# Graph network layer with normalisation, edge attention, softmax aggregation and node update

A Trainium2 kernel in raw Bass, and a series of changes to it. Each change is traced through the code, then its result is given.

The kernel first normalises the node features and, in batches of four 128-row tiles, multiplies them into two node tables, `p_tab` and `q_tab`, in DRAM. It then walks the edges in groups of up to 20 tiles: Pool gathers rows of `p_tab`, the tensor engine adds the edge and window terms through one-hot matrices, and the activation and vector engines form the gated values and the attention logits. A running maximum rescales a window of `acc` before a weighted sum is added into it, and a slower branch recomputes the edge sums when a group's destinations do not fit the window. A last pass over the batches rescales the sums, applies the update network and stores the result. All five engines run their own streams with two-slot buffers, and counted semaphores attached to the producing instructions order them.

## The inputs

The reference program's inputs, by name, type and shape:

~~~text
x: float32 [6250, 64]
src: int32 [206250]
dst: int32 [206250]
edge_attr_32: float32 [206250, 32]
L0_gnn_W1: float32 [160, 64]
L0_gnn_b1: float32 [64]
L0_gnn_W2: float32 [64, 64]
L0_gnn_b2: float32 [64]
L0_gnn_Wa1: float32 [160, 64]
L0_gnn_ba1: float32 [64]
L0_gnn_Wa2: float32 [64, 1]
L0_gnn_ba2: float32 [1]
L0_gnn_Wu1: float32 [128, 64]
L0_gnn_bu1: float32 [64]
L0_gnn_Wu2: float32 [64, 64]
L0_gnn_bu2: float32 [64]
~~~

## The kernel

This version passes the check below. Parts that the changes do not touch are left out, as marked.

~~~python
import concourse.bass as bass
from concourse import mybir
from contextlib import ExitStack
F32 = mybir.dt.float32
BF16 = mybir.dt.bfloat16
I32 = mybir.dt.int32
ALU = mybir.AluOpType
ACT = mybir.ActivationFunctionType
AX = mybir.AxisListType
def build(nc, x, src, dst, ef, W1, b1, W2, b2, Wa1, ba1, Wa2, ba2, Wu1, bu1, Wu2, bu2, out):
    N, D = x.shape
    E, DE = ef.shape
    U = W2.shape[0]
    P = 128
    H2 = 2 * U
    TG = 20
    GE = TG * P
    NG = -(-E // GE)
    LAST = NG - 1
    TQ = 4
    NQ = TG // TQ
    TL = -(-(E - LAST * GE) // (TQ * P)) * TQ
    DUP = LAST * GE + TL * P - E
    WIN = P - DE
    NT = -(-N // P)
    NP = NT * P
    LT = N - (NT - 1) * P
    NBT = 4
    NB = NT // NBT
    assert NT == NB * NBT + 1 and H2 == P and DE * TQ == P and NG % 2 == 1 and NB % 2 == 0
    HALVES = [(0, 6 * NBT), (6 * NBT, NT)]
    EPS = 1e-5
    LOW = -3.0e38
    p_tab = nc.dram_tensor("p_tab", (N, H2), F32).ap()
    q_tab = nc.dram_tensor("q_tab", (N, H2), F32).ap()
    ctx = ExitStack()
    with ctx:
        def sb(name, shape, dt=F32):
            return ctx.enter_context(nc.sbuf_tensor(name, shape, dt))
        def sem(name):
            return ctx.enter_context(nc.semaphore(name))
        def flat(t):
            return t[:].rearrange("p a b -> p (a b)")
# ... lines 44 to 114 left out
        bank = [ctx.enter_context(nc.psum_tensor(f"bank{i}", [P, 512], F32)) for i in range(6)]
        ps_prep = ctx.enter_context(nc.psum_tensor("ps_prep", [P, 1024], F32))
# ... lines 117 to 161 left out
        ext_ok, g_acc0, g_dve, g_silu, g_rel = sem("ext_ok"), sem("g_acc0"), sem("g_dve"), sem("g_silu"), sem("g_rel")
        def wait(eng, s, n):
            if not (isinstance(n, int) and n <= 0):
                eng.wait_ge(s, n)
        def groups(eng, body):
            body(0, 0)
            body(1, 1)
            with eng.Fori(1, LAST // 2 - 1) as pair:
                body(pair * 2, 0)
                body(pair * 2 + 1, 1)
            body(LAST - 2, 0)
            body(LAST - 1, 1)
            body(LAST, 0)
        def batches(eng, body):
            body(0, 0, NBT)
            body(1, 1, NBT)
            with eng.Fori(1, NB // 2 - 1) as pair:
                body(pair * 2, 0, NBT)
                body(pair * 2 + 1, 1, NBT)
            body(NB - 2, 0, NBT)
            body(NB - 1, 1, NBT)
            body(NB, 0, 1)
        def is_last(g):
            return isinstance(g, int) and g == LAST
        def following(g):
            return tuple(g + k if not isinstance(g, int) or g + k <= LAST else None for k in (1, 2))
        def tiles(g):
            return TL if is_last(g) else TG
        def edge0(g):
            return E - TL * P if is_last(g) else g * GE
        def per(a, g, n):
            return (g - a) * (n // 2) + n
        def stored(eng, st):
            eng.wait_ge(st[0], 16 * (NB // 2 + 1))
            eng.wait_ge(st[1], 16 * (NB // 2))
        def nodes_of(b, ahead):
            if not isinstance(b, int) or b + ahead < NB:
                return NBT
            return 1 if b + ahead == NB else 0
        def parts(t, q):
            return t[:, q * TQ:(q + 1) * TQ, :]
        def load_src(eng, g, a, s):
            e0, T = edge0(g), tiles(g)
            eng.dma_start(src_i[:, a, 0:T], src[bass.ds(e0, T * P)].rearrange("(p t) -> p t", t=T)).then_inc(s, 16)
        def load_edges(eng, g, a, s):
            e0, T = edge0(g), tiles(g)
            eng.dma_start(dst_i[:, a, 0:T], dst[bass.ds(e0, T * P)].rearrange("(p t) -> p t", t=T)).then_inc(s, 16)
            eng.dma_start(ef_sb[:, a, 0:T * DE], ef[bass.ds(e0, T * P), :].rearrange("(p t) f -> p (t f)", t=T)).then_inc(s, 16)
# ... lines 210 to 213 left out
        WS = 16 * (2 * 2 + 9)
        block = ctx.enter_context(nc.Block())
        @block.sync
        def _(sp):
            h0, h1 = HALVES[0][1], HALVES[1][1]
            sp.dma_start(x_sb[:, 0:h0, :], x_t[:, 0:h0, :]).then_inc(x_ld[0], 16)
            sp.dma_start(x_sb[:, h0:h1 - 1, :], x_t[:, h0:h1 - 1, :]).then_inc(x_ld[1], 16)
            sp.wait_ge(zeroed, 1)
            sp.dma_start(x_sb[0:LT, NT - 1, :], x[(NT - 1) * P:N, :]).then_inc(x_ld[1], 16)
            with nc.allow_non_contiguous_dma(reason="one dst of each group"):
                sp.dma_start(first_i[:, 0:LAST], dst[0:LAST * GE].rearrange("(a g e) -> a g e", a=1, e=GE)[:, :, 0]).then_inc(first_ld, 16)
            sp.dma_start(first_i[:, LAST:NG], dst[E - TL * P:E - TL * P + 1][None, :]).then_inc(first_ld, 16)
            for a in range(2):
                sp.dma_start(q_win[WIN:P, a, 0:U], W1[2 * D:2 * D + DE, :]).then_inc(w_ld2, 16)
                sp.dma_start(q_win[WIN:P, a, U:H2], Wa1[2 * D:2 * D + DE, :]).then_inc(w_ld2, 16)
            def load_group(g, a):
                wait(sp, prep_done, g - 1)
                load_edges(sp, g, a, ld[a])
                if not (isinstance(g, int) and g < 2):
                    sp.wait_ge(gath[a][NQ - 1], per(a, g - 2, 16 * TQ))
                load_src(sp, g, a, src_ld[a])
            load_group(0, 0)
            load_group(1, 1)
            def store_rows(tab, tab_t, rows, rows_ok, st):
                def store(b, a, nt):
                    sp.wait_ge(rows_ok, b + 1)
                    if nt > 1:
                        sp.dma_start(tab_t[:, bass.ds(b * NBT, NBT), :], rows[:, a, :, :]).then_inc(st[a], 16)
                    else:
                        sp.dma_start(tab[(NT - 1) * P:N, :], rows[0:LT, a, 0, :]).then_inc(st[a], 16)
                return store
            batches(sp, store_rows(p_tab, p_t, pr, p_ok, p_st))
            batches(sp, store_rows(q_tab, q_t, qr, q_ok, q_st))
            groups(sp, lambda g, a: None if isinstance(g, int) and g < 2 else load_group(g, a))
            def store_out(b, a, nt):
                sp.wait_ge(y_ok, b + 1)
                if nt > 1:
                    sp.dma_start(out_t[:, bass.ds(b * NBT, NBT), :], y[:, a, :, :]).then_inc(out_st[a], 16)
                else:
                    sp.dma_start(out[(NT - 1) * P:N, :], y[0:LT, a, 0, :]).then_inc(out_st[a], 16)
            batches(sp, store_out)
            sp.wait_ge(out_st[0], 16 * (NB // 2 + 1))
            sp.wait_ge(out_st[1], 16 * (NB // 2))
        @block.gpsimd
        def _(pool):
            nc.gpsimd.memset(x_sb[:, NT - 1, :], 0.0).then_inc(zeroed, 1)
            nc.gpsimd.memset(ones[:], 1.0).then_inc(const_ok, 1)
            nc.gpsimd.memset(ident[:], 0.0).then_inc(zeroed, 1)
            nc.gpsimd.memset(mask[:], 0.0).then_inc(zeroed, 1)
            nc.gpsimd.iota(iota[:], [[1, P]], base=0, channel_multiplier=0, allow_small_or_imprecise_dtypes=True).then_inc(const_ok, 1)
            nc.gpsimd.iota(row_no[:], [[0, 1]], base=0, channel_multiplier=-1, allow_small_or_imprecise_dtypes=True).then_inc(const_ok, 1)
            pool.wait_ge(zeroed, 3)
            nc.gpsimd.affine_select(out=ident[:], in_=ident[:], compare_op=ALU.not_equal, fill=1.0,
                                    base=0, pattern=[[-1, P]], channel_multiplier=1).then_inc(ident_ok, 1)
            nc.gpsimd.affine_select(out=mask[:], in_=mask[:], compare_op=ALU.is_gt, fill=1.0,
                                    base=DUP, pattern=[[-1, TL]], channel_multiplier=-TL).then_inc(const_ok, 1)
            pool.wait_ge(ident_ok, 1)
            pool.wait_ge(const_ok, 4)
            nc.gpsimd.memset(h_q[D:D + 1, :, :], 1.0).then_inc(const_ok, 1)
            pool.wait_ge(const_ok, 5)
            nc.gpsimd.memset(hT[D:D + 1, :], 1.0).then_inc(const_ok, 1)
            pool.wait_ge(const_ok, 6)
            nc.gpsimd.memset(su[U:U + 1, :, :], 1.0).then_inc(const_ok, 1)
            pool.wait_ge(const_ok, 7)
            nc.gpsimd.memset(acc[:], 0.0).then_inc(low_ok, 1)
            nc.gpsimd.memset(ref[:], LOW).then_inc(low_ok, 1)
            stored(pool, p_st)
            def gather(g, a):
                pool.wait_ge(src_ld[a], per(a, g, 16))
                for q in range(tiles(g) // TQ):
                    if not (isinstance(g, int) and g < 2):
                        pool.wait_ge(z_ok, (g - 2) * NQ + q + 1)
                        pool.sem_inc(turn, 1)
                    for t in range(q * TQ, (q + 1) * TQ):
                        pool.indirect_dma_start(p_rows[:, a, t * H2:(t + 1) * H2], None, p_tab,
                                                bass.IndirectOffsetOnAxis(src_i[:, a, t:t + 1], 0)).then_inc(gath[a][q], 16)
            groups(pool, gather)
            stored(pool, q_st)
            pool.wait_ge(flag_ok, 1)
            misfit = pool.value_load(flag[0:1, 0:1], min_val=0, max_val=1)
            with pool.If(misfit == 1):
                nc.gpsimd.iota(tile0[:], [[P, NT]], base=0, channel_multiplier=0,
                               allow_small_or_imprecise_dtypes=True).then_inc(g_step, 1)
                def gather_all(g):
                    pool.wait_ge(g_start, g + 1)
                    load_src(pool, g, 0, g_ld)
                    load_edges(pool, g, 0, g_ld)
                    pool.wait_ge(g_ld, (g + 1) * 48)
                    pool.sem_inc(turn, 1)
                    for t in range(tiles(g)):
                        pool.indirect_dma_start(p_rows[:, 0, t * H2:(t + 1) * H2], None, p_tab,
                                                bass.IndirectOffsetOnAxis(src_i[:, 0, t:t + 1], 0)).then_inc(g_gath, 16)
                        pool.indirect_dma_start(p_rows[:, 1, t * H2:(t + 1) * H2], None, q_tab,
                                                bass.IndirectOffsetOnAxis(dst_i[:, 0, t:t + 1], 0)).then_inc(g_gath, 16)
# ... lines 308 to 312 left out
        def _(act):
# ... lines 314 to 318 left out
            act.dma_start(w_q[D:D + 1, U:H2], ba1[None, :]).then_inc(w_ld, 16)
            act.dma_start(wa2[:], Wa2.rearrange("a b -> b a").broadcast_to([P, U])).then_inc(w_ld2, 16)
            act.dma_start(ba2c[:], ba2[None, :].broadcast_to([P, 1])).then_inc(w_ld2, 16)
            act.dma_start(w2e[0:U, :], W2).then_inc(w_ld2, 16)
            act.dma_start(w2e[U:U + 1, :], b2[None, :]).then_inc(w_ld2, 16)
# ... lines 324 to 328 left out
            for h, (t0, t1) in enumerate(HALVES):
                act.wait_ge(xc_ok, h + 1)
                nc.scalar.activation(sq[:, t0:t1, :], xc[:, t0:t1, :], ACT.Square).then_inc(sq_ok, 1)
            act.wait_ge(var_ok, len(HALVES))
            nc.scalar.activation(stat[:, 3, :], stat[:, 0, :], ACT.Sqrt).then_inc(std_ok, 1)
            def node_rows(b, a, nt):
                n = nt * P
                act.wait_ge(hT_done, b + 1)
                wait(act, p_done, b - 1)
                nc.scalar.activation(h_p[0:D, a, 0:n], ps_hT[a][0:D, 0:n], ACT.Relu).then_inc(hst_ok, 1)
                nc.scalar.activation(hT[0:D, bass.ds(b * NBT * P, n)], ps_hT[a][0:D, 0:n], ACT.Relu).then_inc(hT_ok, 1)
            batches(act, node_rows)
            def copy_h(b, a, nt):
                wait(act, q_done, b - 1)
                act.sem_inc(turn, 1)
                nc.scalar.activation(h_q[0:D, a, 0:nt * P], hT[0:D, bass.ds(b * NBT * P, nt * P)], ACT.Copy).then_inc(hq_ok, 1)
            def node_units(b, a, nt):
                if nodes_of(b, 1):
                    copy_h(b + 1, 1 - a, nodes_of(b, 1))
                act.wait_ge(uh_done, b + 1)
                act.sem_inc(turn, 1)
                nc.scalar.activation(hT[0:D, bass.ds(b * NBT * P, nt * P)], ps_uh[a][0:U, 0:nt * P], ACT.Copy).then_inc(uh_ok, 1)
            act.wait_ge(hT_ok, NB + 1)
            copy_h(0, 0, NBT)
            batches(act, node_units)
            def window(g, a):
                wait(act, z_done, (g - 1) * NQ)
                node = act.value_load(base_i[0:1, bass.ds(g, 1)], min_val=0, max_val=N - WIN)
                act.dma_start(q_win[0:WIN, a, :], q_tab[bass.ds(node, WIN), :]).then_inc(win_ld[a], 16)
            def copy_efT(dst_a, T):
                for j in range(TQ):
                    last = nc.scalar.copy(comb[WIN:P, dst_a, 0:T * P].rearrange("p (q j e) -> p q j e", j=TQ, e=P)[:, :, j, :],
                                          ps_prep[j * DE:(j + 1) * DE, 0:T * DE].rearrange("p (q e) -> p q e", e=P))
                return last
            def copy_relT(g, a):
                act.wait_ge(prep_done, g + 1)
                wait(act, row_done, g * NQ)
                nc.scalar.copy(relT[0:tiles(g), :], ps_relT[0:tiles(g), :]).then_inc(relT_ok, 1)
            def one_hots(g, a, qs):
                qs = [q for q in qs if q < tiles(g) // TQ]
                for q in qs:
                    bank_q = ps_row[(q + a) % 2][0:WIN, :]
                    act.wait_ge(row_done, g * NQ + q + 1)
                    nc.scalar.activation(bank_q, bank_q, ACT.Abs, bias=row_no[0:WIN, :]).then_inc(abs_ok, 1)
                for q in qs:
                    act.wait_ge(abs_ok, g * NQ + q + 1)
                    nc.scalar.activation(comb[0:WIN, a, q * 512:(q + 1) * 512], ps_row[(q + a) % 2][0:WIN, :], ACT.Relu,
                                         scale=-1.0, bias=ones[0:WIN, 0:1]).then_inc(comb_ok, 1)
            stored(act, q_st)
            act.wait_ge(base_ok, 1)
            act.wait_ge(const_ok, 7)
            window(0, 0)
            copy_relT(0, 0)
# ... lines 382 to 385 left out
            def group(g, a):
# ... lines 387 to 389 left out
                for q in range(tiles(g) // TQ):
                    act.wait_ge(z_ok, g * NQ + q + 1)
                    nc.scalar.activation(parts(th, q), parts(z, q), ACT.Tanh, scale=0.5).then_inc(th_ok, 1)
                    if nxt is not None:
                        if q == 0:
                            copy_efT(1 - a, tiles(nxt)).then_inc(efT_ok, 1)
                        else:
                            one_hots(nxt, 1 - a, ([0, 1], [2, 3], [4], [])[q - 1])
# ... lines 398 to 410 left out
                def group_any(g):
                    act.wait_ge(g_prep, g + 1)
                    copy_efT(0, tiles(g)).then_inc(g_efT, 1)
                    for q in range(tiles(g) // TQ):
                        act.wait_ge(g_zok, g * NQ + q + 1)
                        nc.scalar.activation(parts(th, q), parts(z, q), ACT.Tanh, scale=0.5).then_inc(g_th, 1)
                    act.wait_ge(g_negm, g + 1)
                    nc.scalar.activation(w[:, 0:tiles(g)], lgb[:, 0:tiles(g)], ACT.Exp, bias=neg_max[:, 1:2]).then_inc(g_w, 1)
                    nc.scalar.activation(fade[:, 0:1], neg_max[:, 0:1], ACT.Exp, scale=-1.0, bias=neg_max[:, 1:2]).then_inc(g_w, 1)
                group_any(0)
                with act.Fori(1, LAST) as g:
                    group_any(g)
                group_any(LAST)
            act.wait_ge(sums_ok, 1)
            def fade_ref(b, a, nt):
                c = bass.ds(b * NBT * P, nt * P)
                nc.scalar.activation(ref[:, c], ref[:, c], ACT.Exp, bias=last_neg[0:rows65, :]).then_inc(refx_ok, 1)
            def update(b, a, nt):
                n = nt * P
                act.wait_ge(u_ok, b + 1)
                wait(act, su_ok, b - 1)
                act.sem_inc(turn, 1)
                nc.scalar.activation(thu[:, a, 0:n], hT[0:U, bass.ds(b * NBT * P, n)], ACT.Tanh, scale=0.5).then_inc(thu_ok, 1)
                if nodes_of(b, 2):
                    fade_ref(b + 2, a, nodes_of(b, 2))
            for b in range(2):
                fade_ref(b, b % 2, NBT)
            batches(act, update)
        @block.tensor
        def _(pe):
            pe.wait_ge(ident_ok, 1)
            pe.wait_ge(w_ld, 96)
            def transpose_rows(b, a, nt):
                pe.wait_ge(hn_ok, b + 1)
                wait(pe, hT_ok, b - 1)
                pe.sem_inc(turn, 1)
                for t in range(NBT):
                    last = nc.tensor.transpose(ps_hT[a][0:D, t * P:(t + 1) * P], hn[:, a, t, :], ident[:])
                last.then_inc(hT_done, 1)
            def node_rows(b, a, nt):
                if nodes_of(b, 1):
                    transpose_rows(b + 1, 1 - a, nodes_of(b, 1))
                pe.wait_ge(hst_ok, b + 1)
                wait(pe, p_ok, b - 1)
                for t in range(nt):
                    last = nc.tensor.matmul(ps_p[a][:, t * H2:(t + 1) * H2], h_p[0:D, a, t * P:(t + 1) * P], w_p[:], start=True, stop=True)
                last.then_inc(p_done, 1)
            transpose_rows(0, 0, NBT)
            batches(pe, node_rows)
            pe.wait_ge(const_ok, 7)
            pe.wait_ge(base_ok, 1)
            nc.tensor.matmul(ps_small[:, 0:NG], ones[0:1, :], base_f[:], start=True, stop=True).then_inc(baseB_done, 1)
            pe.wait_ge(w_ld2, WS)
            def node_units(b, a, nt):
                pe.wait_ge(hq_ok, b + 1)
                wait(pe, q_ok, b - 1)
                for t in range(nt):
                    last = nc.tensor.matmul(ps_q[a][:, t * H2:(t + 1) * H2], h_q[:, a, t * P:(t + 1) * P], w_q[:], start=True, stop=True)
                last.then_inc(q_done, 1)
                wait(pe, uh_ok, b - 1)
                nc.tensor.matmul(ps_uh[a][0:U, 0:nt * P], wu1h[:], hT[:, bass.ds(b * NBT * P, nt * P)], start=True, stop=True).then_inc(uh_done, 1)
            batches(pe, node_units)
            pe.wait_ge(baseB_ok, 1)
            pe.wait_ge(sel_ok, 1)
            pe.wait_ge(uh_ok, NB + 1)
            pe.wait_ge(q_ok, NB + 1)
            pe.wait_ge(p_ok, NB + 1)
# ... lines 478 to 482 left out
            def transpose_ef(a, T):
                for q in range(T // TQ):
                    last = nc.tensor.transpose(ps_prep[:, q * P:(q + 1) * P], ef_sb[:, a, q * P:(q + 1) * P], ident[:])
                return last
            def prepare(g, a):
                pe.wait_ge(rel_ok, g + 1)
                pe.wait_ge(ld[a], per(a, g, 32))
                wait(pe, efT_ok, g)
                pe.sem_inc(turn, 1)
                transpose_ef(a, tiles(g))
                nc.tensor.transpose(ps_relT[0:tiles(g), :], rel[:, a, 0:tiles(g)], ident[:]).then_inc(prep_done, 1)
            def spread(g, a, qs):
                T = tiles(g)
                for q in [q for q in qs if q < T // TQ]:
                    if q == 0:
                        pe.wait_ge(relT_ok, g + 1)
                    wait(pe, comb_ok, g * NQ + q - 1)
                    pe.sem_inc(turn, 1)
                    for t in range(q * TQ, (q + 1) * TQ):
                        last = nc.tensor.matmul(ps_row[(q + a) % 2][:, (t % TQ) * P:(t % TQ + 1) * P], sel[0:T, t, :], relT[0:T, :], start=True, stop=True)
                    last.then_inc(row_done, 1)
# ... lines 504 to 506 left out
            prepare(1, 1)
            def zmm(g, a, q):
                if q == 0:
                    pe.wait_ge(efT_ok, g + 1)
                    pe.wait_ge(win_ld[a], per(a, g, 16))
                wait(pe, z_ok, g * NQ + q - 1)
                pe.wait_ge(comb_ok, g * NQ + q + 1)
                for t in range(q * TQ, (q + 1) * TQ):
                    last = nc.tensor.matmul(ps_z[(q + a) % 2][:, (t % TQ) * H2:(t % TQ + 1) * H2], comb[:, a, t * P:(t + 1) * P], q_win[:, a, :],
                                            start=True, stop=True)
                last.then_inc(z_done, 1)
            def sums(g, a, t0, t1):
                T = tiles(g)
                for t in range(t0, min(t1, T)):
                    last = nc.tensor.matmul(ps_part[0:rows65, 0:WIN], v[:, t, :], hot[:, a, t * WIN:(t + 1) * WIN], start=(t == 0), stop=(t == T - 1))
                    if t == T - 1:
                        last.then_inc(part_done, 1)
            def group(g, a):
# ... lines 525 to 531 left out
                    nc.tensor.transpose(ps_small[0:1, P:2 * P], bad[:, 2:3], ident[:]).then_inc(badT_done, 1)
                pe.wait_ge(pmax_ok, g + 1)
                nc.tensor.transpose(ps_small[0:1, 0:P], pmax[:], ident[:]).then_inc(maxT_done, 1)
                if nxt is not None:
                    zmm(nxt, 1 - a, 0)
                    zmm(nxt, 1 - a, 1)
                pe.wait_ge(gmax_ok, g + 1)
                nc.tensor.matmul(ps_small[:, 0:1], ones[0:1, :], gmax[:], start=True, stop=True).then_inc(maxB_done, 1)
                if nxt2 is not None:
                    prepare(nxt2, a)
                if nxt is not None:
                    zmm(nxt, 1 - a, 2)
                pe.wait_ge(v_ok, g + 1)
                pe.wait_ge(hot_ok, g + 1)
                wait(pe, acc_ok, g)
                sums(g, a, 0, TG // 2)
                if nxt is not None and tiles(nxt) > 3 * TQ:
                    zmm(nxt, 1 - a, 3)
                sums(g, a, TG // 2, TG)
            for q in range(4):
                zmm(0, 0, q)
            groups(pe, group)
            pe.wait_ge(flag_ok, 1)
            misfit = pe.value_load(flag[0:1, 0:1], min_val=0, max_val=1)
            with pe.If(misfit == 1):
                def group_any(g):
                    pe.wait_ge(g_ld, (g + 1) * 48)
                    pe.sem_inc(turn, 1)
                    T = tiles(g)
                    transpose_ef(0, T).then_inc(g_prep, 1)
                    pe.wait_ge(g_efT, g + 1)
                    for q in range(T // TQ):
                        wait(pe, g_zok, g * NQ + q - 1)
                        pe.sem_inc(turn, 1)
                        for t in range(q * TQ, (q + 1) * TQ):
# ... lines 567 to 574 left out
                    def tile_sums(i):
                        pe.wait_ge(g_hot, i + 1)
                        for t in range(T):
                            last = nc.tensor.matmul(ps_part[0:rows65, 0:P], v[:, t, :], hot_g[:, t, :], start=(t == 0), stop=(t == T - 1))
                        last.then_inc(g_part, 1)
# ... lines 580 to 589 left out
            def aggregate(b, a, nt):
                pe.wait_ge(scaled_ok, b + 1)
                wait(pe, u_ok, b - 1)
                nc.tensor.matmul(ps_u[a][0:U, 0:nt * P], wws[:], acc[:, bass.ds(b * NBT * P, nt * P)], start=True, stop=True).then_inc(u_done, 1)
            def update(b, a, nt):
                if nodes_of(b, 2):
                    aggregate(b + 2, a, nodes_of(b, 2))
                pe.wait_ge(su_ok, b + 1)
                wait(pe, y_ok, b - 1)
                for t in range(nt):
                    last = nc.tensor.matmul(ps_y[a][:, t * D:(t + 1) * D], su[:, a, t * P:(t + 1) * P], wu2e[:], start=True, stop=True)
                last.then_inc(y_done, 1)
# ... lines 602 to 605 left out
        def _(dve):
            steps = [0]
            def chain(ins):
                steps[0] += 1
                ins.then_inc(dve_step, 1)
                dve.wait_ge(dve_step, steps[0])
            for h, (t0, t1) in enumerate(HALVES):
# ... lines 613 to 615 left out
                chain(nc.vector.tensor_scalar(stat[:, 1, ts], stat[:, 0, ts], 1.0 / D, None, ALU.mult))
                nc.vector.tensor_tensor(xc[:, ts, :], x_sb[:, ts, :], stat[:, 1, ts].unsqueeze(2).broadcast_to(big), ALU.subtract).then_inc(xc_ok, 1)
            for h, (t0, t1) in enumerate(HALVES):
                ts = slice(t0, t1)
# ... lines 620 to 629 left out
            def normalise(b, a, nt):
                wait(dve, hT_done, b - 1)
                ts = bass.ds(b * NBT, nt)
                nc.vector.tensor_tensor(hn[:, a, 0:nt, :], xc[:, ts, :], stat[:, 5, ts].unsqueeze(2).broadcast_to([P, nt, D]), ALU.mult).then_inc(hn_ok, 1)
            def node_rows(b, a, nt):
                if nodes_of(b, 2):
                    normalise(b + 2, a, nodes_of(b, 2))
                dve.wait_ge(p_done, b + 1)
                wait(dve, p_st[a], 8 * (b - a))
                nc.vector.tensor_copy(pr[:, a, 0:nt, :], ps_p[a][:, 0:nt * H2]).then_inc(p_ok, 1)
            dve.wait_ge(rstd_ok, 1)
# ... lines 641 to 648 left out
            chain(nc.vector.tensor_reduce(bad1[:, 0:1], back[:, 0:LAST], AX.X, ALU.max))
            dve.wait_ge(ident_ok, 1)
            nc.vector.tensor_copy(sel[:], ident[0:TG, 0:TG].unsqueeze(2).broadcast_to([TG, TG, P])).then_inc(sel_ok, 1)
            dve.wait_ge(baseB_done, 1)
            nc.vector.tensor_copy(base[:], ps_small[:, 0:NG]).then_inc(baseB_ok, 1)
            def node_units(b, a, nt):
                dve.wait_ge(q_done, b + 1)
                wait(dve, q_st[a], 8 * (b - a))
                nc.vector.tensor_copy(qr[:, a, 0:nt, :], ps_q[a][:, 0:nt * H2]).then_inc(q_ok, 1)
            batches(dve, node_units)
# ... lines 659 to 665 left out
            dve.wait_ge(ww_done, 2)
            nc.vector.tensor_copy(ww[:], ps_ww[0:rows65, 0:U]).then_inc(ww_ok, 1)
            nc.vector.memset(zp[:], 0.0)
            dve.wait_ge(const_ok, 7)
            dve.wait_ge(baseB_ok, 1)
            def window(g, a):
                dve.wait_ge(ld[a], per(a, g, 32))
                T = tiles(g)
                nc.vector.tensor_scalar(rel[:, a, 0:T], dst_i[:, a, 0:T], base[:, bass.ds(g, 1)], None, ALU.subtract).then_inc(rel_ok, 1)
                dve.wait_ge(rel_ok, g + 1)
                nc.vector.tensor_reduce(rel_hi[:, bass.ds(g, 1)], rel[:, a, 0:T], AX.X, ALU.max).then_inc(ext_ok, 1)
                nc.vector.tensor_reduce(rel_lo[:, bass.ds(g, 1)], rel[:, a, 0:T], AX.X, ALU.min).then_inc(ext_ok, 1)
            def one_hots(g, a):
                T = tiles(g)
                nc.vector.tensor_tensor(hot[:, a, 0:T * WIN].rearrange("p (t n) -> p t n", t=T), iota[:, 0:WIN].unsqueeze(1).broadcast_to([P, T, WIN]),
                                        rel[:, a, 0:T].unsqueeze(2).broadcast_to([P, T, WIN]), ALU.is_equal).then_inc(hot_ok, 1)
            def add_part(g, a):
                node = dve.value_load(base_i[0:1, bass.ds(g, 1)], min_val=0, max_val=N - WIN)
                dve.wait_ge(part_done, g + 1)
                win = acc[:, bass.ds(node, WIN)]
                nc.vector.scalar_tensor_tensor(win, win, fade[0:rows65, a:a + 1], ps_part[0:rows65, 0:WIN], ALU.mult, ALU.add).then_inc(acc_ok, 1)
                nc.vector.tensor_scalar(ref[:, bass.ds(node, WIN)], ones[0:rows65, 0:WIN], neg_max[0:rows65, bass.ds(g, 1)], -1.0, ALU.mult, ALU.mult).then_inc(ref_ok, 1)
                nc.vector.scalar_tensor_tensor(zp[:], zp[:], fade[:, a:a + 1], wsum[:, a:a + 1], ALU.mult, ALU.add).then_inc(ref_ok, 1)
            def silu_logits(q, th_sem, th_count, s_sem, base_count):
                dve.wait_ge(th_sem, th_count)
                nc.vector.scalar_tensor_tensor(parts(s2, q), parts(th, q), 1.0, parts(z, q), ALU.add, ALU.mult).then_inc(s_sem, 1)
                dve.wait_ge(s_sem, base_count + 1)
                nc.vector.tensor_tensor(parts(z, q)[:, :, U:H2], parts(s2, q)[:, :, U:H2], wa2h[:].unsqueeze(1).broadcast_to([P, TQ, U]), ALU.mult).then_inc(s_sem, 1)
                dve.wait_ge(s_sem, base_count + 2)
                nc.vector.tensor_reduce(lg[:, q * TQ:(q + 1) * TQ], parts(z, q)[:, :, U:H2], AX.X, ALU.add).then_inc(s_sem, 1)
            def weigh(ws, T, a):
                nc.vector.tensor_reduce(wsum[:, a:a + 1], ws[:, 0:T], AX.X, ALU.add)
                nc.vector.tensor_copy(v[:, 0:T, U:U + 1], ws[:, 0:T].unsqueeze(2))
                return nc.vector.tensor_tensor(v[:, 0:T, 0:U], s2[:, 0:T, 0:U], ws[:, 0:T].unsqueeze(2).broadcast_to([P, T, U]), ALU.mult)
            window(0, 0)
            window(1, 1)
            one_hots(0, 0)
            dve.wait_ge(low_ok, 2)
            def add_rows(g, a, q):
                dve.wait_ge(z_done, g * NQ + q + 1)
                dve.wait_ge(gath[a][q], per(a, g, 16 * TQ))
                nc.vector.tensor_tensor(parts(z, q), ps_z[(q + a) % 2][:].rearrange("p (t u) -> p t u", t=TQ),
                                        p_rows[:, a, q * 512:(q + 1) * 512].rearrange("p (t u) -> p t u", t=TQ), ALU.add).then_inc(z_ok, 1)
            def group(g, a):
                nxt, nxt2 = following(g)
                first = isinstance(g, int) and g == 0
                T = tiles(g)
                for q in range(T // TQ):
                    if q + 1 < T // TQ:
                        add_rows(g, a, q + 1)
                    if q == (2 if nxt2 is not None else 0):
                        if nxt2 is not None:
                            window(nxt2, a)
                        elif nxt is None:
                            dve.wait_ge(ext_ok, 2 * NG)
                            chain(nc.vector.tensor_reduce(bad[:, 0:1], rel_hi[:], AX.X, ALU.max))
                            chain(nc.vector.tensor_reduce(bad[:, 1:2], rel_lo[:], AX.X, ALU.min))
                            chain(nc.vector.tensor_scalar(bad[:, 0:1], bad[:, 0:1], float(1 - WIN), None, ALU.add))
                            nc.vector.scalar_tensor_tensor(bad[:, 2:3], bad[:, 1:2], -1.0, bad[:, 0:1], ALU.mult, ALU.max).then_inc(bad_ok, 1)
                    if q == 0:
                        wait(dve, v_ok, g)
                    silu_logits(q, th_ok, g * NQ + q + 1, s_ok, (g * NQ + q) * 3)
                    if q == 1 and not first:
                        add_part(g - 1, 1 - a)
                    if q == 1:
                        if nxt is None:
                            dve.wait_ge(badT_done, 1)
                            chain(nc.vector.tensor_reduce(bad1[:, 1:2], ps_small[0:1, P:2 * P], AX.X, ALU.max))
                            chain(nc.vector.tensor_tensor(bad1[:, 2:3], bad1[:, 1:2], bad1[:, 0:1], ALU.max))
                            nc.vector.tensor_scalar(flag[:], bad1[:, 2:3], 0.0, None, ALU.is_gt).then_inc(flag_ok, 1)
                dve.wait_ge(s_ok, (g * NQ + T // TQ) * 3)
                nc.vector.tensor_scalar(lgb[:, 0:T], lg[:, 0:T], ba2c[:], None, ALU.add).then_inc(lg_ok, 1)
                dve.wait_ge(lg_ok, g + 1)
                nc.vector.tensor_reduce(pmax[:], lgb[:, 0:T], AX.X, ALU.max).then_inc(pmax_ok, 1)
                if nxt is not None:
                    one_hots(nxt, 1 - a)
                dve.wait_ge(maxT_done, g + 1)
                nc.vector.tensor_reduce(gmax[:], ps_small[0:1, 0:P], AX.X, ALU.max).then_inc(gmax_ok, 1)
                if nxt is not None:
                    add_rows(nxt, 1 - a, 0)
                dve.wait_ge(maxB_done, g + 1)
                nm = neg_max[:, bass.ds(g, 1)]
                if first:
                    nc.vector.tensor_scalar(nm, ps_small[:, 0:1], -1.0, None, ALU.mult).then_inc(negm_ok, 1)
                else:
                    nc.vector.scalar_tensor_tensor(nm, ps_small[:, 0:1], -1.0, neg_max[:, bass.ds(g - 1, 1)], ALU.mult, ALU.min).then_inc(negm_ok, 1)
                dve.wait_ge(w_ok, 2 * g + 2)
                ws = w
                if nxt is None:
                    nc.vector.tensor_tensor(wm[:, 0:T], w[:, 0:T], mask[:], ALU.mult).then_inc(wm_ok, 1)
                    dve.wait_ge(wm_ok, 1)
                    ws = wm
                weigh(ws, T, a).then_inc(v_ok, 1)
            add_rows(0, 0, 0)
            groups(dve, group)
            add_part(LAST, 0)
            dve.wait_ge(ref_ok, 2 * NG)
            nc.vector.tensor_copy(last_neg[:], neg_max[:, LAST:NG]).then_inc(low_ok, 1)
            misfit = dve.value_load(flag[0:1, 0:1], min_val=0, max_val=1)
            with dve.If(misfit == 1):
# ... lines 766 to 771 left out
                def group_any(g):
# ... lines 773 to 775 left out
                    T = tiles(g)
                    def link(ins):
                        k[0] += 1
                        ins.then_inc(g_dve, 1)
                        dve.wait_ge(g_dve, g * per_group + k[0])
# ... lines 781 to 808 left out
                    def tile_sums(i, count):
                        nc.vector.tensor_scalar(rel[:, 1, 0:T], rel[:, 0, 0:T], tile0[:, bass.ds(i, 1)], None, ALU.subtract).then_inc(g_rel, 1)
                        dve.wait_ge(g_rel, count + 1)
                        nc.vector.tensor_tensor(hot_g[:, 0:T, :], iota[:].unsqueeze(1).broadcast_to([P, T, P]),
                                                rel[:, 1, 0:T].unsqueeze(2).broadcast_to([P, T, P]), ALU.is_equal).then_inc(g_hot, 1)
                        dve.wait_ge(g_part, count + 1)
                        cols = acc[:, bass.ds(i * P, P)]
                        nc.vector.tensor_tensor(cols, cols, ps_part[0:rows65, 0:P], ALU.add).then_inc(g_acc, 1)
                        dve.wait_ge(g_acc, count + 1)
# ... lines 818 to 835 left out
            def rescale(b, a, nt):
                dve.wait_ge(refx_ok, b + 1)
                c = bass.ds(b * NBT * P, nt * P)
                nc.vector.tensor_tensor(acc[:, c], acc[:, c], ref[:, c], ALU.mult).then_inc(scaled_ok, 1)
            def whole_u(b, a, nt):
                dve.wait_ge(u_done, b + 1)
                c = bass.ds(b * NBT * P, nt * P)
                nc.vector.tensor_tensor(hT[0:U, c], hT[0:U, c], ps_u[a][0:U, 0:nt * P], ALU.add).then_inc(u_ok, 1)
            def whole_y(b, a, nt):
                dve.wait_ge(y_done, b + 1)
                wait(dve, out_st[a], 8 * (b - a))
                nc.vector.tensor_tensor(y[:, a, 0:nt, :], ps_y[a][:, 0:nt * D].rearrange("p (t d) -> p t d", t=nt),
                                        x_sb[:, bass.ds(b * NBT, nt), :], ALU.add).then_inc(y_ok, 1)
            def update(b, a, nt):
                if nodes_of(b, 2):
                    rescale(b + 2, a, nodes_of(b, 2))
                if nodes_of(b, 1):
                    whole_u(b + 1, 1 - a, nodes_of(b, 1))
                dve.wait_ge(thu_ok, b + 1)
                wait(dve, y_done, b - 1)
                nc.vector.scalar_tensor_tensor(su[0:U, a, 0:nt * P], thu[:, a, 0:nt * P], 1.0, hT[0:U, bass.ds(b * NBT * P, nt * P)],
                                               ALU.add, ALU.mult).then_inc(su_ok, 1)
                if not (isinstance(b, int) and b == 0):
                    whole_y(b - 1, 1 - a, NBT)
# ... lines 860 to 864 left out
_INS = ["x", "src", "dst", "edge_attr_32"] + ["L0_gnn_" + n for n in
        ("W1", "b1", "W2", "b2", "Wa1", "ba1", "Wa2", "ba2", "Wu1", "bu1", "Wu2", "bu2")]
def kernel(**inputs):
# ... lines 868 to 872 left out
    for name in _INS:
        a = np.ascontiguousarray(inputs[name])
        arrays[name] = a
        args.append(nc.dram_tensor(name, a.shape, mybir.dt.from_np(a.dtype), kind="ExternalInput").ap())
    args.append(nc.dram_tensor("out", inputs["x"].shape, F32, kind="ExternalOutput").ap())
# ... lines 878 to 881 left out
~~~

## The check

Each version is built for the chip and then run in the instruction-level simulator with its race detector on. The run must end, and the outputs must be finite and agree with the reference within bounds. A version can fail by a data race (a PSUM bank conflict among them), a semaphore race, a deadlock, NaN or inf, wrong values, a read of memory that it has not written, or a refusal by the build. The simulator fills memory that was never written with NaN and refuses most reads of bytes that still belong to an earlier tile.

## Change 1, to the kernel above

~~~diff
--- before.py
+++ after.py
@@ -267,14 +267,9 @@
                                     base=0, pattern=[[-1, P]], channel_multiplier=1).then_inc(ident_ok, 1)
             nc.gpsimd.affine_select(out=mask[:], in_=mask[:], compare_op=ALU.is_gt, fill=1.0,
                                     base=DUP, pattern=[[-1, TL]], channel_multiplier=-TL).then_inc(const_ok, 1)
-            pool.wait_ge(ident_ok, 1)
-            pool.wait_ge(const_ok, 4)
             nc.gpsimd.memset(h_q[D:D + 1, :, :], 1.0).then_inc(const_ok, 1)
-            pool.wait_ge(const_ok, 5)
             nc.gpsimd.memset(hT[D:D + 1, :], 1.0).then_inc(const_ok, 1)
-            pool.wait_ge(const_ok, 6)
             nc.gpsimd.memset(su[U:U + 1, :, :], 1.0).then_inc(const_ok, 1)
-            pool.wait_ge(const_ok, 7)
             nc.gpsimd.memset(acc[:], 0.0).then_inc(low_ok, 1)
             nc.gpsimd.memset(ref[:], LOW).then_inc(low_ok, 1)
             stored(pool, p_st)
@@ -340,13 +335,11 @@
             batches(act, node_rows)
             def copy_h(b, a, nt):
                 wait(act, q_done, b - 1)
-                act.sem_inc(turn, 1)
                 nc.scalar.activation(h_q[0:D, a, 0:nt * P], hT[0:D, bass.ds(b * NBT * P, nt * P)], ACT.Copy).then_inc(hq_ok, 1)
             def node_units(b, a, nt):
                 if nodes_of(b, 1):
                     copy_h(b + 1, 1 - a, nodes_of(b, 1))
                 act.wait_ge(uh_done, b + 1)
-                act.sem_inc(turn, 1)
                 nc.scalar.activation(hT[0:D, bass.ds(b * NBT * P, nt * P)], ps_uh[a][0:U, 0:nt * P], ACT.Copy).then_inc(uh_ok, 1)
             act.wait_ge(hT_ok, NB + 1)
             copy_h(0, 0, NBT)
@@ -429,7 +422,6 @@
                 n = nt * P
                 act.wait_ge(u_ok, b + 1)
                 wait(act, su_ok, b - 1)
-                act.sem_inc(turn, 1)
                 nc.scalar.activation(thu[:, a, 0:n], hT[0:U, bass.ds(b * NBT * P, n)], ACT.Tanh, scale=0.5).then_inc(thu_ok, 1)
                 if nodes_of(b, 2):
                     fade_ref(b + 2, a, nodes_of(b, 2))
@@ -722,8 +714,6 @@
                             chain(nc.vector.tensor_reduce(bad[:, 1:2], rel_lo[:], AX.X, ALU.min))
                             chain(nc.vector.tensor_scalar(bad[:, 0:1], bad[:, 0:1], float(1 - WIN), None, ALU.add))
                             nc.vector.scalar_tensor_tensor(bad[:, 2:3], bad[:, 1:2], -1.0, bad[:, 0:1], ALU.mult, ALU.max).then_inc(bad_ok, 1)
-                    if q == 0:
-                        wait(dve, v_ok, g)
                     silu_logits(q, th_ok, g * NQ + q + 1, s_ok, (g * NQ + q) * 3)
                     if q == 1 and not first:
                         add_part(g - 1, 1 - a)
~~~

The change removes the `ident_ok` and `const_ok` waits between Pool's setup memsets, three `turn` increments on the activation engine, and the vector engine's `v_ok` wait before `silu_logits`. Two things are to be checked: whether `weigh` has finished reading `s2` before the next group's `silu_logits` overwrites it, and whether every reader of the rows set in `h_q`, `hT` and `su` is ordered after those memsets.

`weigh` closes a group with a `tensor_tensor` that reads `s2` and raises `v_ok`. The next group's first `silu_logits` writes `parts(s2, 0)` after its own wait for `th_ok`, whose `Tanh` waits for a `z_ok` raised before `weigh`; the `z_done` that `add_rows` waits for in between does not depend on `weigh` either. That overwrite is unordered, first in group 1.

`const_ok` is raised seven times: `ones`, `iota`, `row_no`, `mask`, `h_q`, `hT`, `su`. `pe.wait_ge(const_ok, 7)` stands ahead of the tensor engine's `node_units`, so the readers of the three rows are ordered.

Pool's own writes remain. The `affine_select` on `mask` covers 128 partitions, and the memset of `h_q[D:D + 1, :, :]` behind it writes one row at partition 64, in the block 64 to 79: `H2 == P` makes `U` 64, and the copy of `ps_uh[a][0:U, ...]` into `hT[0:D, ...]` makes `D` equal to `U`. The last Pool wait before either is `pool.wait_ge(zeroed, 3)`. The Trainium skill, page "GPSIMD Engine Reference", states that completion does not hold back the next Pool instruction and that consecutive ones are no barrier between Q7 cores. It has core k serve partitions 16k to 16k + 15 of every instruction; counted from each instruction's first partition, that puts the memset's one row on core 0 and rows 64 to 79 of `mask` on core 4. Both writes can then be in that block at once: a race in setup, met before any group reaches the `s2` fault.

Verdict: it fails with a data race.

Result: the version failed with a data race.

~~~text
RaceCondition: Serialization hazard (Pool instruction with Q7 core 4 writing SBUF partitions 64-79 then Pool instruction with Q7 core 0 writing SBUF partitions 64-79): the earlier instruction is Pool instruction #13 and engine Pool is only synchronized with Pool instructions through #8 when the current instruction issues; two Q7 cores both reading, or both writing, the same 16 SBUF partitions at the same time can corrupt data and hang the Pool engine (seen on trn2 hardware). Make the Pool engine wait for the earlier instruction's completion before it issues the current one.
Earlier instruction:
[cut]
~~~

## Change 2, to the kernel above

~~~diff
--- before.py
+++ after.py
@@ -346,8 +346,7 @@
                 if nodes_of(b, 1):
                     copy_h(b + 1, 1 - a, nodes_of(b, 1))
                 act.wait_ge(uh_done, b + 1)
-                act.sem_inc(turn, 1)
-                nc.scalar.activation(hT[0:D, bass.ds(b * NBT * P, nt * P)], ps_uh[a][0:U, 0:nt * P], ACT.Copy).then_inc(uh_ok, 1)
+                nc.scalar.copy(hT[0:D, bass.ds(b * NBT * P, nt * P)], ps_uh[a][0:U, 0:nt * P]).then_inc(uh_ok, 1)
             act.wait_ge(hT_ok, NB + 1)
             copy_h(0, 0, NBT)
             batches(act, node_units)
~~~

The change replaces the `ACT.Copy` activation that moves `ps_uh` into `hT` with `nc.scalar.copy` and removes the `turn` increment before it. Two things are to be checked: whether the copy stays behind the `uh_done` wait in a form the build accepts, and whether `copy_h` and the matmul into `ps_uh` have finished reading a batch's `hT` columns before the copy overwrites them.

`act.wait_ge(uh_done, b + 1)` stays directly in front of the copy. `uh_done` is attached to the matmul into `ps_uh[a]`, one per batch, so at `b + 1` the product of batch `b` is complete. `nc.scalar.copy` already moves PSUM to SBUF behind waits in `copy_relT`, and one wait in front of a `bass.ds` operand is what `rescale` issues. The build takes this form, and the values are those of `ACT.Copy` without scale or bias.

`copy_h` for batch `b` reads the same `hT` columns and raises `hq_ok`. It is issued one batch early, and ScalarE's queue is strict FIFO, so the tensor engine's `pe.wait_ge(hq_ok, b + 1)` includes it. Behind that wait the engine issues the matmul that reads `hT[:, bass.ds(b * NBT * P, nt * P)]`, and its completion raises `uh_done`. The overwrite therefore follows both readers. `uh_ok` still rises once per batch, so `wait(pe, uh_ok, b - 1)` keeps guarding the two `ps_uh` slots.

Verdict: it passes the check.

Result: the version passed the check.

## Change 3, on top of change 2

~~~diff
--- before.py
+++ after.py
@@ -228,6 +228,7 @@
                 sp.dma_start(q_win[WIN:P, a, U:H2], Wa1[2 * D:2 * D + DE, :]).then_inc(w_ld2, 16)
             def load_group(g, a):
                 wait(sp, prep_done, g - 1)
+                wait(sp, ext_ok, 2 * (g - 1))
                 load_edges(sp, g, a, ld[a])
                 if not (isinstance(g, int) and g < 2):
                     sp.wait_ge(gath[a][NQ - 1], per(a, g - 2, 16 * TQ))
@@ -721,8 +722,6 @@
                             chain(nc.vector.tensor_reduce(bad[:, 1:2], rel_lo[:], AX.X, ALU.min))
                             chain(nc.vector.tensor_scalar(bad[:, 0:1], bad[:, 0:1], float(1 - WIN), None, ALU.add))
                             nc.vector.scalar_tensor_tensor(bad[:, 2:3], bad[:, 1:2], -1.0, bad[:, 0:1], ALU.mult, ALU.max).then_inc(bad_ok, 1)
-                    if q == 0:
-                        wait(dve, v_ok, g)
                     silu_logits(q, th_ok, g * NQ + q + 1, s_ok, (g * NQ + q) * 3)
                     if q == 1 and not first:
                         add_part(g - 1, 1 - a)
~~~

The change adds a wait on `ext_ok` to `load_group` on the sync engine and removes the vector engine's `v_ok` wait before `silu_logits`. Two things are to be checked: whether `weigh` has finished reading `s2` before the next group's `silu_logits` overwrites it, and whether `ext_ok` can reach `2 * (g - 1)` without depending on the loads this wait holds back.

At the end of group 0, `weigh` issues a `tensor_tensor` that reads `s2[:, 0:T, 0:U]` and raises `v_ok`. In group 1 the vector engine runs `add_rows` for quarter 1, then `silu_logits` for quarter 0, which writes `parts(s2, 0)` after `th_ok` reaches 6. That `Tanh` waits for `z_ok` at 6, raised by `add_rows(nxt, 1 - a, 0)` before `weigh`. Quarter 1 waits for `zmm(nxt, 1 - a, 1)`, issued ahead of `pe.wait_ge(v_ok, g + 1)`. None of these counts includes `weigh`, so the overwrite of `s2` is unordered against its read. The Trainium skill, page "VectorE: DVE Perf Modes", calls the flush no data fence but saw stale data only without an op in between; `add_rows` intervenes, so the check's rule is what breaks.

`window` raises `ext_ok` twice per group. `load_group(g, a)` waits for the windows of groups 0 to `g - 2`, whose loads are issued earlier; for groups 0 and 1 `wait` emits nothing. No circle forms there, but the race on `s2` stands.

Verdict: it fails with a data race.

Result: the version failed with a data race.

~~~text
RaceCondition: Single-core race (core 0)
WRITE(s2) without proper synchronization with prior op READ(s2) which is DVE instruction #106, but this WRITE is only synchronized with DVE instructions through #103.
Prior Instruction I-3405 : DVE TensorTensor out=[dt.float32@v_set:[[1300, 128], [65, 20], [1, 64]]] in=[dt.float32@s2_set:[[2560, 128], [128, 20], [1, 64]], dt.float32@w_set:[[20, 128], [1, 20], [0, 64]]] op=AluOpType.mult  update:S[v_ok]++1
[cut]
~~~

## Change 4, to the kernel above

~~~diff
--- before.py
+++ after.py
@@ -675,10 +675,12 @@
                 dve.wait_ge(rel_ok, g + 1)
                 nc.vector.tensor_reduce(rel_hi[:, bass.ds(g, 1)], rel[:, a, 0:T], AX.X, ALU.max).then_inc(ext_ok, 1)
                 nc.vector.tensor_reduce(rel_lo[:, bass.ds(g, 1)], rel[:, a, 0:T], AX.X, ALU.min).then_inc(ext_ok, 1)
-            def one_hots(g, a):
+            def one_hots(g, a, k):
                 T = tiles(g)
-                nc.vector.tensor_tensor(hot[:, a, 0:T * WIN].rearrange("p (t n) -> p t n", t=T), iota[:, 0:WIN].unsqueeze(1).broadcast_to([P, T, WIN]),
-                                        rel[:, a, 0:T].unsqueeze(2).broadcast_to([P, T, WIN]), ALU.is_equal).then_inc(hot_ok, 1)
+                t0, n = k * (T // 2), T // 2
+                nc.vector.tensor_tensor(hot[:, a, t0 * WIN:(t0 + n) * WIN].rearrange("p (t n) -> p t n", t=n),
+                                        iota[:, 0:WIN].unsqueeze(1).broadcast_to([P, n, WIN]),
+                                        rel[:, a, t0:t0 + n].unsqueeze(2).broadcast_to([P, n, WIN]), ALU.is_equal).then_inc(hot_ok, 1)
             def add_part(g, a):
                 node = dve.value_load(base_i[0:1, bass.ds(g, 1)], min_val=0, max_val=N - WIN)
                 dve.wait_ge(part_done, g + 1)
@@ -699,7 +701,8 @@
                 return nc.vector.tensor_tensor(v[:, 0:T, 0:U], s2[:, 0:T, 0:U], ws[:, 0:T].unsqueeze(2).broadcast_to([P, T, U]), ALU.mult)
             window(0, 0)
             window(1, 1)
-            one_hots(0, 0)
+            one_hots(0, 0, 0)
+            one_hots(0, 0, 1)
             dve.wait_ge(low_ok, 2)
             def add_rows(g, a, q):
                 dve.wait_ge(z_done, g * NQ + q + 1)
@@ -738,7 +741,7 @@
                 dve.wait_ge(lg_ok, g + 1)
                 nc.vector.tensor_reduce(pmax[:], lgb[:, 0:T], AX.X, ALU.max).then_inc(pmax_ok, 1)
                 if nxt is not None:
-                    one_hots(nxt, 1 - a)
+                    one_hots(nxt, 1 - a, 0)
                 dve.wait_ge(maxT_done, g + 1)
                 nc.vector.tensor_reduce(gmax[:], ps_small[0:1, 0:P], AX.X, ALU.max).then_inc(gmax_ok, 1)
                 if nxt is not None:
@@ -749,6 +752,8 @@
                     nc.vector.tensor_scalar(nm, ps_small[:, 0:1], -1.0, None, ALU.mult).then_inc(negm_ok, 1)
                 else:
                     nc.vector.scalar_tensor_tensor(nm, ps_small[:, 0:1], -1.0, neg_max[:, bass.ds(g - 1, 1)], ALU.mult, ALU.min).then_inc(negm_ok, 1)
+                if nxt is not None:
+                    one_hots(nxt, 1 - a, 1)
                 dve.wait_ge(w_ok, 2 * g + 2)
                 ws = w
                 if nxt is None:
~~~

The change splits `one_hots` into two half-group instructions, each incrementing `hot_ok`, and issues the second half after `neg_max` is written. Two things are to be checked: whether the tensor engine's waits on `hot_ok` and `v_ok` order both halves of `hot` before `sums` reads them, and whether `sums` has finished with a `hot` slot before either half is rewritten.

`T` is 20 or `TL`, both multiples of 4, so the calls with `k` 0 and 1 cover `hot[:, a, 0:T * WIN]` exactly. `hot_ok` reaches `2 * g + 2` once group `g` is built, while the tensor engine still waits for `g + 1`; for group 1 that is 2, which group 0's halves already supply. The other wait, `pe.wait_ge(v_ok, g + 1)`, is raised by the last instruction of `weigh` in group `g`. Both halves for group `g` are issued in group `g - 1`, or up front for group 0. VectorE's queue is strict FIFO with a pipeline flush after each op, so by the end of that `weigh`, many ops later, both halves are written.

In group `g` the calls for `nxt` rewrite the slot of group `g - 1`. Earlier in the same group, at `q == 1`, `add_part(g - 1, 1 - a)` waits for `part_done` at `g`, raised by the last matmul of that group's `sums`. Matmuls complete in program order, so every read of the slot is over. Both halves sit behind this wait; in group 0 they fill slot 1 for the first time.

Verdict: it passes the check.

Result: the version passed the check.

## Change 5, to the kernel above

~~~diff
--- before.py
+++ after.py
@@ -340,7 +340,6 @@
             batches(act, node_rows)
             def copy_h(b, a, nt):
                 wait(act, q_done, b - 1)
-                act.sem_inc(turn, 1)
                 nc.scalar.activation(h_q[0:D, a, 0:nt * P], hT[0:D, bass.ds(b * NBT * P, nt * P)], ACT.Copy).then_inc(hq_ok, 1)
             def node_units(b, a, nt):
                 if nodes_of(b, 1):
@@ -429,7 +428,6 @@
                 n = nt * P
                 act.wait_ge(u_ok, b + 1)
                 wait(act, su_ok, b - 1)
-                act.sem_inc(turn, 1)
                 nc.scalar.activation(thu[:, a, 0:n], hT[0:U, bass.ds(b * NBT * P, n)], ACT.Tanh, scale=0.5).then_inc(thu_ok, 1)
                 if nodes_of(b, 2):
                     fade_ref(b + 2, a, nodes_of(b, 2))
~~~

The change removes the `turn` increments before the `h_q` activation in `copy_h` and before the `thu` activation in `update`. Two things are to be checked: whether the `thu` activation stays ordered behind both the `u_ok` and `su_ok` waits in a form the build accepts, and whether the `h_q` activation stays ordered behind the `q_done` wait in such a form.

Both waits in front of the `thu` activation stay. `act.wait_ge(u_ok, b + 1)` covers `whole_u` of batch `b`, which writes the `hT` columns being read. `wait(act, su_ok, b - 1)` covers the vector engine's read of `thu[:, a, ...]` for batch `b - 2`, the slot's previous user; for batches 0 and 1 it emits nothing. The vector engine's `update` has the same form: `dve.wait_ge(thu_ok, b + 1)`, `wait(dve, y_done, b - 1)`, then an instruction with a `bass.ds` operand. On the activation engine, `node_rows` also puts two waits straight in front of an activation. The build accepts the form, and the activation is held behind both.

In `copy_h`, `wait(act, q_done, b - 1)` stays. `q_done` rises on the last matmul of each batch, and matmuls complete in program order, so the count covers batch `b - 2`, whose `h_q` slot is overwritten. One wait before a `bass.ds` operand is the form of `rescale`. `turn` is raised by Pool, the tensor engine and the activation engine alike, and neither order runs through it.

Verdict: it passes the check.

Result: the version passed the check.

## Change 6, to the kernel above

~~~diff
--- before.py
+++ after.py
@@ -541,15 +541,20 @@
                     prepare(nxt2, a)
                 if nxt is not None:
                     zmm(nxt, 1 - a, 2)
+                if nxt2 is not None:
+                    spread(nxt2, a, [0, 1])
                 pe.wait_ge(v_ok, g + 1)
-                pe.wait_ge(hot_ok, g + 1)
+                pe.wait_ge(hot_ok, 2 * g + 2)
                 wait(pe, acc_ok, g)
                 sums(g, a, 0, TG // 2)
                 if nxt is not None and tiles(nxt) > 3 * TQ:
                     zmm(nxt, 1 - a, 3)
                 sums(g, a, TG // 2, TG)
-            for q in range(4):
-                zmm(0, 0, q)
+            zmm(0, 0, 0)
+            zmm(0, 0, 1)
+            spread(1, 1, [0, 1])
+            zmm(0, 0, 2)
+            zmm(0, 0, 3)
             groups(pe, group)
             pe.wait_ge(flag_ok, 1)
             misfit = pe.value_load(flag[0:1, 0:1], min_val=0, max_val=1)
~~~

The change adds `spread` calls for quarters 0 and 1 of group `nxt2` in the tensor engine's `group` and of group 1 before it, and raises the `hot_ok` wait to `2 * g + 2`. Two things are to be checked: whether `one_hots` increments `hot_ok` to that count before `sums` needs it, and whether each quarter is spread exactly once, so `row_done` matches its waits.

`one_hots` on the vector engine raises `hot_ok` once per call: for group 0 up front, then for `nxt` in each group. Vector group 1 ends with a count of 3, but `sums` of group 1 now waits for 4. The fourth call lies in vector group 2 behind `add_part(1, ...)`, which waits for `part_done` at 2 from those same `sums`. That is a deadlock, in group 1.

Before the diff, `zmm(nxt, 1 - a, 0)` in group 0 needs `comb_ok` at 6, hence `row_done` at 6 from quarter 0 of group 1. That spread needs `relT_ok` at 2, so it follows `prepare(1, 1)` and sits in `group(0, 0)`. The diff keeps it and spreads the quarter earlier too. The new call raises `row_done` to 6 and releases `Abs` on `ps_row[1]`. The kept spread writes `ps_row[1]` again, waiting only for `relT_ok` at 2 and `comb_ok` at 4, neither covering that `Abs`. The Trainium skill, page "PSUM — Partial Sum Buffer", calls such unordered use of one bank a collision; it comes in group 0, first.

Verdict: it fails with a data race.

Result: the version failed with a data race.

~~~text
PsumBankConflict: PSUM bank conflict (core 0): PE WRITE(bank1) and the earlier Activation WRITE(bank1) both use PSUM bank 1, partitions 0-31, and nothing orders them: the earlier instruction is Activation instruction #95 and engine PE is only synchronized with Activation instructions through #87. Two engines may not access one 2048-byte PSUM bank within the same 32-partition quadrant at the same time, reads included and whether or not their bytes overlap (here partitions 0-95 on Activation and 0-127 on PE): the bank is one single-ported RAM per partition and the hardware does not arbitrate. On trn2 the NEFF runs to completion and NRT reports TRAINIUM_NC_ERROR_TYPE_PSUM_COLLISION (NRT_EXEC_COMPLETED_WITH_ERR, code 1004), a colliding read can return corrupted data and a colliding Activation or DVE write is mostly dropped; measured for every pairing of a PE write, an Activation read or write and a DVE read or write in one block, clean across quadrants and across banks. Order the two with a semaphore wait, or put them on different banks. (neuron-cc's scheduler fences such pairs, in a pass concourse does not run; Tile serializes the accesses to each PSUM bank.)
[cut]
~~~
